# A change to a kernel

A Trainium2 kernel in raw Bass. Each change is traced through the code before it is run; then its result is given, and at the end why.

## The inputs

The reference program's inputs, by name, type and shape:

~~~text
x: float32 [8, 256, 256]
ctx_2048: float32 [8, 1601, 256]
g_xattn: float32 [2]
g_ffn: float32 [2]
L0_xattn_Wq: float32 [256, 256]
L0_xattn_bq: float32 [256]
L0_xattn_Wkv: float32 [256, 512]
L0_xattn_bkv: float32 [512]
L0_xattn_Wp: float32 [256, 256]
L0_xattn_bp: float32 [256]
L0_ffn_W_r: float32 [8, 256]
L0_ffn_b_r: float32 [8]
L0_ffn_W1: float32 [1024, 256]
L0_ffn_b1: float32 [1024]
L0_ffn_W2: float32 [256, 1024]
L0_ffn_b2: float32 [256]
L0_ffn_A1: float32 [8, 8, 256]
L0_ffn_B1: float32 [8, 1024, 8]
L0_ffn_A2: float32 [8, 8, 1024]
L0_ffn_B2: float32 [8, 256, 8]
L1_xattn_wq: float32 [256, 256]
L1_xattn_bq: float32 [256]
L1_xattn_wkv: float32 [512, 256]
L1_xattn_bkv: float32 [512]
L1_xattn_wp: float32 [256, 256]
L1_xattn_bp: float32 [256]
L1_ffn_gate_w: float32 [1024, 256]
L1_ffn_gate_b: float32 [1024]
L1_ffn_val_w: float32 [1024, 256]
L1_ffn_val_b: float32 [1024]
L1_ffn_out_w: float32 [256, 1024]
L1_ffn_out_b: float32 [256]
~~~

## The kernel

This version passes the check below. Parts that the changes do not touch are left out, as marked.

~~~python
from contextlib import ExitStack
import math
import concourse.bass as bass
from concourse import mybir
F32 = mybir.dt.float32
F16 = mybir.dt.float16
BF16 = mybir.dt.bfloat16
ALU = mybir.AluOpType
ACT = mybir.ActivationFunctionType
AX = mybir.AxisListType
RMAX = bass.bass_isa.ReduceOp.max
P = 128
BANK = 512
HEADS = 16
HD = 16
# ... lines 16 to 33 left out
class Shapes:
    def __init__(self, x_shape, ctx_shape):
        self.B, self.LQ, _ = x_shape
# ... lines 37 to 43 left out
        self.KT = 126
        self.KTILES = (self.NK + self.KT - 1) // self.KT
        self.NE = self.KTILES
        self.KLAST = self.NK - (self.KTILES - 1) * self.KT
        assert 0 < self.KLAST <= self.KT and self.KTILES % 2 == 0
# ... lines 49 to 55 left out
        self.VQ = (self.KTILES + 3) // 4
        self.KT1 = (self.LK + P - 1) // P
        self.K1LAST = self.LK - (self.KT1 - 1) * P
def along(ap, axis, n):
    shape = list(ap.shape)
    return ap.unsqueeze(axis).broadcast_to(shape[:axis] + [n] + shape[axis:])
def on_all_rows(vector):
    return vector.rearrange("(a n) -> a n", a=1).broadcast_to([P, vector.shape[0]])
class Kernel:
# ... lines 65 to 67 left out
    def link(self, eng, ins, sem):
        self.count[id(sem)] = self.count.get(id(sem), 0) + 1
        ins.then_inc(sem, 1)
        eng.wait_ge(sem, self.count[id(sem)])
    def sb(self, ctx, name, shape, dt=F32):
        return ctx.enter_context(self.nc.sbuf_tensor(name, shape, dt))
    def sem(self, ctx, name):
        handle = self.sems.enter_context(self.nc.semaphore(name))
        if self.sems is self.early:
            self.early_sems.append(handle)
        return handle
    def build(self):
        nc, sh = self.nc, self.sh
        with ExitStack() as lasting, ExitStack() as ctx:
# ... lines 82 to 86 left out
            self.onesf = self.sb(ctx, "onesf", [P, P])
# ... lines 88 to 105 left out
            self.d_v0 = dram("d_v0", [HEADS + 1, P, sh.VQ * P], F16)
# ... lines 107 to 156 left out
    def layernorm(self, ctx, tag, xn, extra_loads=None):
# ... lines 158 to 160 left out
            def _(sp):
                if extra_loads:
                    extra_loads(sp)
            @block.vector
            def _(v):
                self.norm_sums(v, nm)
                self.norm_apply(v, nm, xn)
            @block.scalar
            def _(a):
                self.norm_root(a, nm)
# ... lines 171 to 184 left out
            def _(pe):
                for b in range(banks):
                    if b >= 8:
                        pe.wait_ge(taken, before + b - 7)
                    for i in range(per):
                        c, t = jobs[per * b + i]
                        last = pe.transpose(bank(b)[:, i * P:(i + 1) * P], src[:, t, c * P:(c + 1) * P], ident[:, :])
                    last.then_inc(full, 1)
            @block.vector
            def _(v):
                for b in range(banks):
                    c, t = jobs[per * b]
                    v.wait_ge(full, before + b + 1)
                    v.tensor_copy(dst[:, c, t * P:(t + per) * P], bank(b)).then_inc(taken, 1)
                v.wait_ge(taken, before + banks)
# ... lines 200 to 204 left out
    def to_tokens(self, tag, srcT, W, rows=D):
# ... lines 206 to 209 left out
            def _(pe):
                for t in range(sh.NT):
                    for c in range(2):
                        ins = pe.matmul(self.PS[:, t // 2, (t % 2) * D:(t % 2 + 1) * D],
                                        srcT[:, c, t * P:(t + 1) * P], W[:, c, :],
                                        start=(c == 0), stop=(c == 1))
                self.link(pe, ins, self.pe)
    def tokens_psum(self):
        return self.PS[:, :, :].rearrange("p b (u d) -> p (b u) d", d=D)[:, 0:self.sh.NT, :]
    def first_queries_second_keys(self):
# ... lines 220 to 227 left out
        with ExitStack() as ctx:
# ... lines 229 to 257 left out
            zeroed, made, ones = self.sem(ctx, "zeroed"), self.sem(ctx, "id_made"), self.sem(ctx, "v1_ones")
# ... lines 259 to 337 left out
            def _(g):
                g.memset(pick[:, :], 0.0).then_inc(zeroed, 1)
                g.memset(self.idf[:, :], 0.0).then_inc(zeroed, 1)
                g.memset(self.idb[:, :], 0.0).then_inc(zeroed, 1)
                g.memset(self.onesf[:, :], 1.0).then_inc(zeroed, 1)
                g.wait_ge(zeroed, 4)
                for i in range(3):
                    g.memset(pick[32 * i:32 * i + 1, :], 1.0).then_inc(zeroed, 1)
                    g.wait_ge(zeroed, 5 + i)
# ... lines 347 to 368 left out
            def _(pe):
# ... lines 370 to 416 left out
                pe.wait_ge(zeroed, 7)
# ... lines 418 to 433 left out
            def _(a):
                def middle(j, m, k0, wd):
                    a.wait_ge(k_rest, j + 1)
                    a.activation(kp[:, m, 1, k0:k0 + wd], kt[:, j % 2, 0:wd], ACT.Copy).then_inc(k_mid, 1)
# ... lines 438 to 448 left out
                def value_tile(b, j, t):
# ... lines 450 to 455 left out
                    a.activation(vv[0:n, slot, t - t0, :, 0:HD], self.PS[0:n, 2 + j % 2, 0:D].rearrange("p (h d) -> p h d", d=HD),
                                 ACT.Copy).then_inc(v_taken, 1)
# ... lines 458 to 476 left out
            def _(v):
# ... lines 478 to 503 left out
                for r in range(NT // 2):
                    v.wait_ge(q_ps, r + 1)
                    v.tensor_tensor(xn[:, 2 * r:2 * r + 2, :], self.PS[:, Q_BANK + r % 4, :].rearrange("p (t d) -> p t d", d=D),
                                    along(bq[:, :], 1, 2), ALU.add).then_inc(q_taken, 1)
# ... lines 508 to 516 left out
                L(v.tensor_tensor(tg, qg, along(st[:, 1, :], 2, HD), ALU.mult))
                L(v.tensor_scalar(ig, tg, ROUND, ROUND, ALU.add, ALU.subtract))
                L(v.tensor_tensor(qg, ig, along(st[:, 0, :], 2, HD), ALU.mult))
# ... lines 520 to 527 left out
    def first_keys(self):
        nc, sh, w = self.nc, self.sh, self.w
        KT, NKT = sh.KT, sh.KTILES
        GT = 2
        NG = NKT // GT
        GW = GT * KT
        self.vctx = ExitStack()
        self.v_raw = self.sb(self.vctx, "v_raw", [P, NKT, D])
        self.v_top = self.sb(self.vctx, "v_top", [P, GT, D])
        with ExitStack() as ctx:
# ... lines 538 to 549 left out
            sk = self.sb(ctx, "k_scales", [P, HEADS, NKT])
# ... lines 551 to 565 left out
            stored = [self.sem(ctx, f"k_stored{i}") for i in range(2)]
            zeroed = self.sem(ctx, "k_zeroed")
# ... lines 568 to 570 left out
            def tiles(g):
                return [(j, min(KT, sh.NK - (g * GT + j) * KT)) for j in range(GT)]
            def spans(g):
                tl = tiles(g)
                return [(slice(0, GT), KT)] if all(n == KT for _, n in tl) else [(slice(j, j + 1), n) for j, n in tl]
            NDMA_OUT = 2 + 1
            @block.sync
            def _(sp):
# ... lines 579 to 587 left out
                def store(g):
                    n = keys(g)
                    sp.wait_ge(kT_ready, g + 1)
                    for c in range(2):
                        sp.dma_start(self.d_k0[:, 8 * c:8 * c + 8, :, g * GW:g * GW + n].rearrange("i h d n -> (h d) i n"),
                                     kT[:, g % 2, :, c, 0:n]).then_inc(stored[g % 2], 16)
                    sp.dma_start(self.d_inv[0:HEADS, :, g * GW:g * GW + n].rearrange("h d n -> (h d) n"),
                                 iT[:, g % 2, 0:n]).then_inc(stored[g % 2], 16)
# ... lines 596 to 605 left out
                sp.dma_start(self.d_sk[:, 0:HEADS, :], sk[:, :, :]).then_inc(stored[0], 16)
                for i in range(2):
                    sp.wait_ge(stored[i], 16 * (NDMA_OUT * ((NG + 1 - i) // 2) + (i == 0)))
            @block.tensor
            def _(pe):
                pe.wait_ge(ld_w, 32)
                pe.wait_ge(zeroed, 10)
                pe.wait_ge(bias_ready, 3)
                def turn(g):
# ... lines 615 to 618 left out
                    for i in range(4):
                        for c in range(2):
                            for j, n in tiles(g):
                                at = ((i % 2) * 2 + c) * GW + j * KT
                                pe.transpose(self.PS[:, 4 + i // 2, :].bitcast(BF16)[:, at:at + KT],
                                             parts[0:KT, g % 2, i, j, c * P:(c + 1) * P], self.idb[0:KT, 0:KT])
                    for j, n in tiles(g):
                        last = pe.transpose(self.PS[0:HEADS * IROWS, 6, :].bitcast(BF16)[:, j * KT:(j + 1) * KT],
                                            ip[0:KT, g % 2, j, :, :].rearrange("p h r -> p (h r)"), self.idb[0:KT, 0:KT])
                    last.then_inc(parts_T, 1)
                for g in range(NG):
# ... lines 630 to 633 left out
                    for y in range(2):
                        for j, n in tiles(g):
                            kv = self.PS[0:n, 2 * (g % 2) + y, j * D:(j + 1) * D]
                            for c in range(2):
                                pe.matmul(kv, cT[:, g % RC, c, j * KT:j * KT + n], W[:, c, y * D:(y + 1) * D],
# ... lines 639 to 646 left out
            def _(g):
                g.memset(pick[:, :], 0.0).then_inc(zeroed, 1)
                g.wait_ge(zeroed, 1)
                for i in range(3):
                    g.memset(pick[32 * i:32 * i + 1, :], 1.0).then_inc(zeroed, 1)
                    g.wait_ge(zeroed, 2 + i)
                g.memset(self.v_raw[:, NKT - 1, :], 0.0).then_inc(zeroed, 1)
                g.memset(self.v_top[:, :, :], 0.0).then_inc(zeroed, 1)
                g.memset(parts[:, :, :, :, :], 0.0).then_inc(zeroed, 1)
                g.memset(ip[:, :, :, :, :], 0.0).then_inc(zeroed, 1)
                g.memset(sk[:, :, :], 1.0).then_inc(zeroed, 1)
                g.memset(kf[:, :, :, :], 0.0).then_inc(zeroed, 1)
                g.wait_ge(zeroed, 10)
# ... lines 660 to 665 left out
                for i in range(NG):
# ... lines 667 to 670 left out
                    for s, n in spans(i):
# ... lines 672 to 674 left out
                        chained(g.tensor_copy(d[:, :, :, 4:6], along(d[:, :, :, 3], 3, 2)))
# ... lines 676 to 680 left out
            def _(v):
                by_head = lambda ap: ap.rearrange("p t (h d) -> p t h d", d=HD)
                v.wait_ge(zeroed, 10)
# ... lines 684 to 692 left out
                def scales(g):
# ... lines 694 to 697 left out
                    for s, n in spans(g):
# ... lines 699 to 706 left out
                        self.link(v, v.tensor_tensor(by_head(tmp[0:n, b, s, :]), by_head(ps), along(rc, 3, HD), ALU.mult), self.dv)
# ... lines 708 to 731 left out
                def scaled(g):
                    b = g % 2
                    for s, n in spans(g):
                        sc = sk[0:n, :, g * GT + s.start:g * GT + s.stop].rearrange("p h t -> p t h")
                        self.link(v, v.tensor_tensor(by_head(kf[0:n, b, s, :]), by_head(parts[0:n, b, INT, s, :]), along(sc, 3, HD), ALU.mult), self.dv)
# ... lines 737 to 744 left out
                    scaled(g)
                    largest(g)
                rest(NG - 1)
                last(NG - 1)
            @block.scalar
            def _(a):
                def high(g):
                    a.wait_ge(to_cast, 2 * g + 1)
                    a.activation(parts[0:KT, g % 2, HI, :, :], kf[0:KT, g % 2, :, :], ACT.Copy).then_inc(cast, 1)
                def middle(g):
                    a.wait_ge(to_cast, 2 * g + 2)
                    for s, n in spans(g):
                        ins = a.activation(parts[0:n, g % 2, MID, s, :], tmp2[0:n, g % 2, s, :], ACT.Copy)
                    ins.then_inc(cast, 1)
                def values(g):
                    a.wait_ge(kv_ready, g + 1)
                    if g >= 2:
                        a.wait_ge(kv_seen, g)
                    for s, n in spans(g):
                        ps = self.PS[0:n, 2 * (g % 2) + 1, :].rearrange("p (t d) -> p t d", d=D)[:, s, :]
                        a.activation(self.v_raw[0:n, g * GT + s.start:g * GT + s.stop, :], ps, ACT.Copy)
                        ins = a.activation(v_abs[0:n, g % 2, s, :], ps, ACT.Abs)
                    ins.then_inc(v_taken, 1)
                def evacuate(g):
                    a.wait_ge(parts_T, g + 1)
                    if g >= 2:
                        a.wait_ge(stored[g % 2], 16 * NDMA_OUT * (g // 2))
                    for i in range(2):
                        a.activation(kT[:, g % 2, 2 * i:2 * i + 2, :, :].rearrange("p i c n -> p (i c n)"),
                                     self.PS[:, 4 + i, :].bitcast(BF16)[:, 0:4 * GW], ACT.Copy).then_inc(self.ac, 1)
                    a.activation(iT[:, g % 2, :], self.PS[0:HEADS * IROWS, 6, :].bitcast(BF16)[:, 0:GW], ACT.Copy).then_inc(self.ac, 1)
                    self.count[id(self.ac)] += 3
                    a.wait_ge(self.ac, self.count[id(self.ac)])
                    a.sem_inc(kT_ready, 1)
                a.wait_ge(zeroed, 10)
                for g in range(NG):
                    if g >= 3:
                        evacuate(g - 3)
                    if g >= 1:
                        high(g - 1)
                    values(g)
                    if g >= 1:
                        middle(g - 1)
                evacuate(NG - 3)
                high(NG - 1)
                middle(NG - 1)
                evacuate(NG - 2)
                evacuate(NG - 1)
    def first_values(self):
        nc, sh = self.nc, self.sh
        NKT, KT, VQ = sh.KTILES, sh.KT, sh.VQ
        HB = HEADS // 4
        with self.vctx, ExitStack() as ctx:
            top = self.sb(ctx, "v_top_T", [P, 2])
            spread = self.sb(ctx, "v_spread", [P, 2, P])
            amx = self.sb(ctx, "v_amx", [P, D])
            rv = self.sb(ctx, "v_r", [P, D])
            vq = self.sb(ctx, "vq", [P, HEADS // 2, NKT, 2 * HD], F16)
            ones = self.sb(ctx, "v_ones", [P, 2], F16)
            cs = self.sb(ctx, "v_cs", [P, 4, HEADS * VQ])
            hl = self.sb(ctx, "v_hl", [P, 2, HEADS * VQ], F16)
            hlT = self.sb(ctx, "v_hlT", [P, 2, HB, P], F16)
            ident = self.sb(ctx, "v_ident", [P, P], F16)
            top_ready, top_turned = self.sem(ctx, "v_top_ready"), self.sem(ctx, "v_top_turned")
            spread_ready, all_max = self.sem(ctx, "v_spread_ready"), self.sem(ctx, "v_all_max")
            zeroed, scaled = self.sem(ctx, "vq_zeroed"), self.sem(ctx, "v_scaled")
            done, stored, sv_stored = self.sem(ctx, "vq_done"), self.sem(ctx, "vq_stored"), self.sem(ctx, "sv_stored")
            summed, sums_taken = self.sem(ctx, "v_summed"), self.sem(ctx, "v_sums_taken")
            turned, ready = self.sem(ctx, "v_sums_turned"), self.sem(ctx, "v_sums_ready")
            block = ctx.enter_context(nc.Block())
            sums = self.PS[:, 0, 0:HEADS * VQ]
            flat = vq[:, :, :, :].rearrange("p h t d -> p h (t d)")
            rows = HB * VQ
            @block.vector
            def _(v):
                L = lambda ins: self.link(v, ins, self.dv)
                L(v.tensor_tensor(self.v_top[:, 0, :], self.v_top[:, 0, :], self.v_top[:, 1, :], ALU.max))
                v.sem_inc(top_ready, 1)
                L(v.memset(cs[:, :, :], 0.0))
                v.wait_ge(top_turned, 1)
                L(v.tensor_reduce(top[:, :], self.PS[:, 2, 0:2 * P].rearrange("p (c k) -> p c k", c=2)[:, :, 0:KT], AX.X, ALU.max))
                for c in range(2):
                    L(v.tensor_scalar(spread[:, c, :], self.idf[:, :], top[:, c:c + 1], None, ALU.mult))
                v.sem_inc(spread_ready, 1)
                v.wait_ge(all_max, 1)
                L(v.tensor_scalar(amx[:, :], self.PS[:, 3, 0:D], 1.0 / 127.0, 1e-8, ALU.mult, ALU.max))
                v.sem_inc(scaled, 1)
                L(v.reciprocal(rv[:, :], amx[:, :]))
# ... lines 833 to 839 stand in the diff
                            v.wait_ge(summed, 1)
                        L(v.tensor_scalar(vq[0:KT, h, :, 0:HD], self.v_raw[0:KT, :, (8 * c + h) * HD:(8 * c + h + 1) * HD],
                                          ROUND, ROUND, ALU.add, ALU.subtract))
                        v.sem_inc(done, 1)
                L(v.tensor_copy(ident[:, :], self.idf[:, :]))
                v.wait_ge(summed, 2)
                last = NKT * 2 * HD - (VQ - 1) * P
                for g, n in (slice(0, VQ - 1), P), (slice(VQ - 1, VQ), last):
                    pick = lambda a: a.rearrange("p (h q) -> p h q", q=VQ)[0:n, :, g]
                    L(v.tensor_scalar(pick(cs[:, 0, :]), pick(sums), -1.0, None, ALU.mult))
                L(v.tensor_scalar(cs[:, 1, :], cs[:, 0, :], 1.0 / 16.0, None, ALU.mult))
                L(v.tensor_scalar(cs[:, 1, :], cs[:, 1, :], ROUND, ROUND, ALU.add, ALU.subtract))
                L(v.tensor_scalar(cs[:, 2, :], cs[:, 1, :], 16.0, None, ALU.mult))
                L(v.tensor_copy(hl[:, 0, :], cs[:, 2, :]))
                L(v.tensor_tensor(hl[:, 1, :], cs[:, 0, :], cs[:, 2, :], ALU.subtract))
                v.sem_inc(sums_taken, 1)
                v.wait_ge(turned, 1)
                L(v.tensor_copy(hlT[0:rows, :, :, :].rearrange("p x b n -> p (x b n)"), self.PS[0:rows, 1, :].bitcast(F16)))
# ... lines 858 to 868 stand in the diff
                ins.then_inc(top_turned, 1)
                pe.wait_ge(spread_ready, 1)
                pe.matmul(self.PS[:, 3, 0:D], self.onesf[:, :], spread[:, :, :].rearrange("p c k -> p (c k)"),
                          start=True, stop=True).then_inc(all_max, 1)
                for c in range(2):
                    for h in range(8):
                        pe.wait_ge(done, 8 * c + h + 1)
                        for q in range(VQ):
                            n = min(P, NKT * 2 * HD - q * P)
                            col = (8 * c + h) * VQ + q
                            ins = pe.matmul(self.PS[0:n, 0, col:col + 1], flat[0:KT, h, q * P:q * P + n], ones[0:KT, 0:1],
                                            start=True, stop=True)
                    ins.then_inc(summed, 1)
                pe.wait_ge(sums_taken, 1)
                for x in range(2):
                    for b in range(HB):
                        ins = pe.transpose(self.PS[0:rows, 1, :].bitcast(F16)[:, (x * HB + b) * P:(x * HB + b + 1) * P],
                                           hl[:, x, b * rows:(b + 1) * rows], ident[:, :])
                ins.then_inc(turned, 1)
# ... lines 888 to 893 stand in the diff
                    for h in range(8):
                        sp.wait_ge(done, 8 * c + h + 1)
                        sp.dma_start(self.d_v0[8 * c + h, 0:KT, 0:W], flat[0:KT, h, :]).then_inc(stored, 16)
                        if c == 0 and h == 0:
# ... lines 898 to 908 stand in the diff
        NE, NM, NC, KT, QC, QT, PIECES = sh.NE, sh.NM, sh.NC, sh.KT, sh.QC, sh.QT, sh.PIECES
        IB = 2 * NC
        LOOPS = HEADS // 2
        RE = 8
        LAG = 4
        AHEAD = 20
        TURN = NE - 4
        SPLIT = NE - 9
        QW = QC // 4
        V_DMAS = 4
        assert IB == 4 and (IB * NE) % RE == 0 and NE % 2 == 0 and (RE - LAG) >= 2
        LN255 = math.log(255.0)
        K_DMAS, Q_DMAS, O_DMAS = 9, 6, 8
        with ExitStack() as ctx:
            PAD = sh.KTILES * KT + P - KT - sh.NK
            Kb = self.sb(ctx, "a_K", [M_ROWS.stop, 2, sh.NK + PAD], BF16)
            Qb = self.sb(ctx, "a_Q", [M_ROWS.stop, 4, QC], BF16)
            Vb = self.sb(ctx, "a_V", [P, 2, sh.KTILES, 2 * HD], F16)
            skb = self.sb(ctx, "a_sk", [P, 2, sh.KTILES])
            sqb = self.sb(ctx, "a_sq", [P, 2, sh.NT])
            e = self.sb(ctx, "a_e", [KT, RE, QC])
            p = self.sb(ctx, "a_p", [P, RE, QC], F16)
            sel = self.sb(ctx, "a_sel", [P, 2 * HD])
            mx = self.sb(ctx, "a_mx", [P, QT * (sh.WHOLE + 1)])
            ms = self.sb(ctx, "a_ms", [P, 4, QT])
            mparts = self.sb(ctx, "a_mparts", [P, QT, P], BF16)
            og = self.sb(ctx, "a_og", [P, 2, QW])
            init = self.sem(ctx, "a_init")
            ld_k = [self.sem(ctx, f"k_loaded{b}") for b in range(2)]
            ld_v = [self.sem(ctx, f"v_loaded{b}") for b in range(2)]
            ld_q = [self.sem(ctx, f"q_loaded{b}") for b in range(4)]
            FIRST = 5
            ld_first, FIRST_LOADED = self.part_loaded, [16 * (self.ctx_loads[i] + 3) for i in range(FIRST)]
            spare = self.sem(ctx, "spare_head_written")
            scores_e, exp_done = self.sem(ctx, "scores_e"), self.sem(ctx, "exp_done")
            rounded = self.sem(ctx, "rounded")
            av_done, scores_m, max_done = (self.sem(ctx, n) for n in ("av_done", "scores_m", "max_done"))
            m_ready, m_split, m_turned, m_rows = (self.sem(ctx, n) for n in ("m_ready", "m_split", "m_turned", "m_rows"))
            gathered, o_stored = self.sem(ctx, "o_gathered"), [self.sem(ctx, f"o_stored{i}") for i in range(2)]
            chain = self.sem(ctx, "m_chain")
            sp_held, pool_held = self.sem(ctx, "sp_held"), self.sem(ctx, "pool_held")
            block = ctx.enter_context(nc.Block())
            LINKS = 5
            def e_bank(i, s):
                return 2 * ((i + s + (s > TURN)) % 2)
            def t_bank(i):
                return 2 * ((i + TURN + 1) % 2)
            O_BANK, M_BANK = 4, 5
            def key_rows(t):
                return sh.KLAST if t == sh.KTILES - 1 else KT
            stream = [("m", 1, j) for j in range(AHEAD, NM)] + [("m", 2, j) for j in range(AHEAD)]
            order, owed = [], []
            at = 0
            for slot in range(2 * NE):
                s, y = divmod(slot, 2)
                order.append(("e", s, y))
                if (s, y) == (TURN, 1):
                    order.append(("turn",))
                while at * 2 * NE < (slot + 1) * len(stream):
                    order.append(stream[at])
                    at += 1
                if y == 1:
                    if s < LAG:
# ... lines 972 to 978 left out
            def _(g):
# ... lines 980 to 991 left out
                def split(it, ii, first=False):
# ... lines 993 to 1004 left out
                    g.tensor_copy(hi, along(ms[:, 2, :], 2, 3)).then_inc(chain, 1)
# ... lines 1006 to 1008 left out
                    g.tensor_copy(mid, along(ms[:, 3, :], 2, 2)).then_inc(chain, 1)
# ... lines 1010 to 1012 left out
                def body(it, i):
                    for s in range(NE):
                        kk = i * NE + s
                        rows = key_rows(s)
                        held(exp_done, it * (IB * NE) + kk + 1)
                        g.tensor_scalar(p[0:rows, kk % RE, :], e[0:rows, kk % RE, :], 1.0, SHIFT,
# ... lines 1019 to 1036 left out
            def load_v(sp, h, b, at):
                r = slice(at * P // V_DMAS, (at + 1) * P // V_DMAS)
                sp.dma_start(Vb[r, b, :, :].rearrange("p t d -> p (t d)"), self.d_v0[h, r, 0:sh.KTILES * 2 * HD]).then_inc(ld_v[b], 16)
# ... lines 1040 to 1123 left out
            def _(pe):
                def e_half(g, i, s, y, first_body):
# ... lines 1126 to 1133 left out
                    last = pe.matmul(self.PS[:, e_bank(i, s) + y, :], Kb[0:E_ROWS, (i // NC) % 2, s * KT:s * KT + P],
# ... lines 1135 to 1204 left out
            def _(a):
                def gather(n, b, o_used):
# ... lines 1207 to 1209 left out
                    a.activation(og[:, b, :], self.PS[:, O_BANK, 0:QW], ACT.Copy).then_inc(gathered, 1)
                def rows(n, b, bank):
                    a.wait_ge(m_turned, n + 1)
                    a.activation(Qb[M_AT:M_AT + IROWS, b, :], self.PS[M_AT:M_AT + IROWS, bank, :].bitcast(BF16),
                                 ACT.Copy).then_inc(m_rows, 1)
                def body(g, i, first_body):
                    n = g * IB + i
                    hb = i // NC
                    for s in range(NE):
# ... lines 1219 to 1225 left out
                        a.activation(e[0:r, kk % RE, :], self.PS[0:r, e_bank(i, s):e_bank(i, s) + 2, :], ACT.Exp,
                                     scale=skb[0:r, hb, s:s + 1]).then_inc(exp_done, 1)
# ... lines 1228 to 1234 left out
                        if s == TURN:
                            rows(n + 1, (i + 1) % 4, t_bank(i))
                a.wait_ge(init, 5)
                rows(0, 0, 2)
# ... lines 1239 to 1279 left out
    def project(self, layer):
# ... lines 1281 to 1283 left out
        with ExitStack() as ctx:
# ... lines 1285 to 1312 left out
            if layer == 0:
                rx = self.sb(ctx, "pr_rows", [P, 2, NT, P])
                spread = self.sem(ctx, "pr_spread")
                with nc.Block() as block:
                    @block.scalar
                    def _(a):
                        a.wait_ge(r_ready, 1)
                        for c in range(2):
                            a.activation(rx[:, c, :, :].rearrange("p t (h d) -> p t h d", d=HD), along(r[:, :, 8 * c:8 * c + 8], 3, HD),
                                         ACT.Copy).then_inc(spread, 1)
                    @block.sync
                    def _(sp):
                        load(sp)
                        sp.wait_ge(ld_w, 48)
                    @block.tensor
                    def _(pe):
                        turn_sums(pe)
                        for c in range(2):
                            pe.wait_ge(spread, c + 1)
                            for t in range(NT):
                                ins = pe.transpose(self.PS[:, 4 * c + t // 4, (t % 4) * P:(t % 4 + 1) * P],
                                                   rx[:, c, t, :], self.idf[:, :])
                            ins.then_inc(turned, 1)
                    @block.vector
                    def _(v):
                        reciprocals(v)
                        v.wait_ge(ld_w, 48)
                        v.wait_ge(ld_o, 32)
                        for c in range(2):
                            v.wait_ge(turned, c + 1)
                            self.link(v, v.scalar_tensor_tensor(out=o[:, c, :], in0=o[:, c, :], scalar=sv[:, c:c + 1],
                                                                in1=self.PS[:, 4 * c:4 * c + 4, :].rearrange("p b n -> p (b n)"),
                                                                op0=ALU.mult, op1=ALU.mult), self.dv)
                with nc.Block() as block:
                    @block.tensor
                    def _(pe):
                        for t in range(NT):
                            for c in range(2):
                                ins = pe.matmul(self.PS[:, t // 2, (t % 2) * D:(t % 2 + 1) * D], o[:, c, t * P:(t + 1) * P], W[:, c, :],
                                                start=(c == 0), stop=(c == 1))
                            if t % 2 == 1:
                                ins.then_inc(full, 1)
                    @block.vector
                    def _(v):
                        for b in range(NT // 2):
                            y, xs = yt[:, b % 2], self.x[:, 2 * b:2 * b + 2, :]
                            v.wait_ge(full, b + 1)
                            self.link(v, v.tensor_tensor(y, self.PS[:, b, :].rearrange("p (t d) -> p t d", d=D), along(bp[:, :], 1, 2),
                                                         ALU.add), self.dv)
                            self.link(v, v.scalar_tensor_tensor(out=xs, in0=y, scalar=self.gates[:, layer:layer + 1], in1=xs,
                                                                op0=ALU.mult, op1=ALU.add), self.dv)
# ... lines 1364 to 1372 left out
            with nc.Block() as block:
                @block.sync
                def _(sp):
                    load(sp)
                    sp.wait_ge(ld_w, 32)
                @block.tensor
                def _(pe):
                    turn_sums(pe)
                    self.turn_int_weight(pe, wi, sw, 1, 2)
                    pe.wait_ge(ld_o, 32)
                    pe.wait_ge(r_ready, 1)
                    pe.wait_ge(self.weight_taken, self.weights)
                    for b in range(NT // 2):
                        for t in (2 * b, 2 * b + 1):
                            for c in range(2):
                                ins = pe.transpose(self.PS[:, b, (t % 2) * D + c * P:(t % 2) * D + (c + 1) * P], o[:, c, t * P:(t + 1) * P],
                                                   self.idf[:, :])
                        ins.then_inc(turned, 1)
                @block.vector
                def _(v):
                    v.wait_ge(ld_w, 32)
                    self.int_weight(v, W, wi, wT, sw, st, self.gates[:, layer:layer + 1], 1, 2)
                    self.link(v, v.tensor_scalar(bp[:, :], bp[:, :], self.gates[:, layer:layer + 1], None, ALU.mult), self.dv)
                    self.link(v, v.tensor_tensor(self.x[:, :, :], self.x[:, :, :], along(bp[:, :], 1, NT), ALU.add), self.dv)
                    reciprocals(v)
                    for b in range(NT // 2):
                        v.wait_ge(turned, b + 1)
                        by_head = lambda ap: ap.rearrange("p t (h d) -> p t h d", d=HD)
                        ts = slice(2 * b, 2 * b + 2)
                        self.link(v, v.tensor_tensor(by_head(ot[:, ts, :]), by_head(self.PS[:, b, :].rearrange("p (t d) -> p t d", d=D)),
                                                     along(r[:, ts, :], 3, HD), ALU.mult), self.dv)
                    self.int_rows(v, ot, oi, sx[:, 0, :], sx[:, 1, :])
            self.transpose_rows("_po", oi, oT, BF16)
            with nc.Block() as block:
                @block.tensor
                def _(pe):
                    for t in range(NT):
                        for c in range(2):
                            ins = pe.matmul(self.PS[:, t // 2, (t % 2) * D:(t % 2 + 1) * D], oT[:, c, t * P:(t + 1) * P], wT[:, c, :],
                                            start=(c == 0), stop=(c == 1))
                        if t % 2 == 1:
                            ins.then_inc(full, 1)
                @block.vector
                def _(v):
                    for b in range(NT // 2):
                        y = yt[:, b % 2]
                        v.wait_ge(full, b + 1)
                        self.link(v, v.tensor_tensor(y, self.PS[:, b, :].rearrange("p (t d) -> p t d", d=D), along(sw[:, :], 1, 2),
                                                     ALU.mult), self.dv)
                        for i in range(2):
                            t = 2 * b + i
                            self.link(v, v.scalar_tensor_tensor(out=self.x[:, t, :], in0=y[:, i, :], scalar=sx[:, 0, t:t + 1],
                                                                in1=self.x[:, t, :], op0=ALU.mult, op1=ALU.add), self.dv)
    def int_rows(self, v, src, dst, scale, recip):
        self.link(v, v.tensor_reduce(scale, src[:, :, :], AX.X, ALU.max, apply_absolute_value=True), self.dv)
        self.link(v, v.tensor_scalar(scale, scale, 1.0 / 127.0, 1e-8, ALU.mult, ALU.max), self.dv)
        self.link(v, v.reciprocal(recip, scale), self.dv)
        self.link(v, v.tensor_tensor(src[:, :, :], src[:, :, :], along(recip, 2, D), ALU.mult), self.dv)
        self.link(v, v.tensor_scalar(dst[:, :, :], src[:, :, :], ROUND, ROUND, ALU.add, ALU.subtract), self.dv)
    def int_weight(self, v, src, ints, turned, rows, st, factor, b0, b1):
# ... lines 1433 to 1439 left out
        self.link(v, v.tensor_copy(rows[:, :], self.PS[:, b1, 0:D]), self.dv)
        v.sem_inc(self.weight_taken, 1)
    def turn_int_weight(self, pe, ints, rows, b0, b1):
# ... lines 1443 to 1447 left out
        pe.matmul(self.PS[:, b1, 0:D], self.onesf[:, :], self.w_spread[:, :, :].rearrange("p c k -> p (c k)"),
                  start=True, stop=True).then_inc(self.weight_turned, 1)
    def qdq_rows(self, v, src, dst, scale, recip, n):
        self.link(v, v.tensor_reduce(scale, src, AX.X, ALU.max, apply_absolute_value=True), self.dv)
        self.link(v, v.tensor_scalar(scale, scale, 1.0 / 127.0, 1e-8, ALU.mult, ALU.max), self.dv)
        self.link(v, v.reciprocal(recip, scale), self.dv)
        self.link(v, v.tensor_tensor(dst, src, along(recip, 2, D), ALU.mult), self.dv)
        self.link(v, v.tensor_scalar(dst, dst, ROUND, ROUND, ALU.add, ALU.subtract), self.dv)
        self.link(v, v.tensor_tensor(dst, dst, along(scale, 2, D), ALU.mult), self.dv)
# ... lines 1457 to 1462 left out
            def _(pe):
                for c in range(2):
                    for t in range(2):
                        last = pe.transpose(self.PS[:, 0, (2 * c + t) * P:(2 * c + t + 1) * P], src[:, t, c * P:(c + 1) * P], self.idf[:, :])
                last.then_inc(full, 1)
            @block.vector
            def _(v):
                v.wait_ge(full, 1)
                self.link(v, v.tensor_copy(dst[:, :, :].rearrange("p c o -> p (c o)"), self.PS[:, 0, :]), self.dv)
    def moe(self):
# ... lines 1473 to 1478 left out
        with ExitStack() as ctx:
# ... lines 1480 to 1493 left out
            with ExitStack() as c1:
# ... lines 1495 to 1554 left out
                def _(g):
                    for i in range(EXPERTS):
                        g.memset(ranks[:, i:i + 1], float(EXPERTS - i)).then_inc(ranked, 1)
                    g.memset(part[:, :], 1.0 / (2 * RANK)).then_inc(ranked, 1)
                @block.scalar
                def _(a):
                    a.wait_ge(shifted, 1)
                    a.activation(pr[:, :, :], pr[:, :, :], ACT.Exp).then_inc(exped, 1)
                    a.wait_ge(turned, 1)
                    for i in range(2):
                        a.activation(zT[:, i * 2 * CH:(i + 1) * 2 * CH], self.PS[:, 4 + 2 * i:6 + 2 * i, :].rearrange("p b n -> p (b n)"),
                                     ACT.Copy).then_inc(z_taken, 1)
                    for c in range(NCH):
                        a.wait_ge(w_ready, c + 1)
                        a.activation(wb[:, :, c * CH:(c + 1) * CH], self.PS[:, 2 * c:2 * c + 2, :], ACT.Copy)
                @block.vector
                def _(v):
                    L = lambda ins: self.link(v, ins, self.dv)
                    e3 = lambda a: along(a, 2, EXPERTS)
                    t3 = lambda a: along(a, 1, NT)
# ... lines 1575 to 1594 left out
                    for k in range(2):
                        L(v.tensor_scalar(mask[k].rearrange("p t (e r) -> p t e r", r=RANK), along(oh[:, k, :, :], 3, RANK),
# ... lines 1597 to 1600 left out
                    for k in range(2):
                        L(v.tensor_tensor(mask[k], mask[k], along(wk[:, k, :], 2, ER), ALU.mult))
# ... lines 1603 to 1670 left out
                def _(a):
                    def gelu(c, f, k):
                        m = c * NF + f
                        a.wait_ge(h_ready[k], m + 1)
                        a.activation(hT[:, c % 2, k, f, :], self.PS[:, m % 3, :], ACT.Gelu_apprx_tanh,
                                     bias=b1[:, f:f + 1]).then_inc(h_done[k], 1)
                    for c in range(NCH):
                        if c >= 2:
                            a.wait_ge(u_ready, c - 1)
                            a.wait_ge(hc_ready, (c - 1) * NF)
                        for f in range(NF):
                            gelu(c, f, 0)
                            if f >= 1:
                                gelu(c, f - 1, 1)
                        gelu(c, NF - 1, 1)
# ... lines 1686 to 1712 left out
    def second_queries(self):
        nc, sh, w = self.nc, self.sh, self.w
        NT = sh.NT
        with ExitStack() as ctx:
# ... lines 1717 to 1734 left out
                def _(v):
                    self.qdq_rows(v, xn[:, :, :], tmp[:, :, :], st[:, 0, :], st[:, 1, :], NT)
                    self.qdq_rows(v, W[:, :, :], Wd[:, :, :], st2[:, 0:2], st2[:, 2:4], 2)
# ... lines 1738 to 1740 left out
            with nc.Block() as block:
                @block.vector
                def _(v):
                    q = xn[:, :, :]
                    self.link(v, v.tensor_tensor(q, self.tokens_psum(), along(bq[:, :], 1, NT), ALU.add), self.dv)
                    self.link(v, v.tensor_scalar(q, q, 0.25, None, ALU.mult), self.dv)
                    self.split3(v, q, parts[:, 0], parts[:, 1], parts[:, 2], tmp[:, :, :])
            stored = self.sem(ctx, "q1_stored")
            for i in range(3):
                self.transpose_rows(f"_q1{i}", parts[:, i], pT, BF16)
                with nc.Block() as block:
                    @block.sync
                    def _(sp):
                        for c in range(2):
                            for b in range(sh.B):
                                sp.dma_start(self.d_q1[i, b, 8 * c:8 * c + 8].rearrange("h d n -> (h d) n"),
                                             pT[:, c, b * sh.LQ:(b + 1) * sh.LQ]).then_inc(stored, 16)
                            sp.dma_start(self.d_q1[i, sh.B, 8 * c:8 * c + 8].rearrange("h d n -> (h d) n"),
                                         pT[:, c, 0:sh.LQ]).then_inc(stored, 16)
                        sp.wait_ge(stored, 32 * (sh.B + 1) * (i + 1))
    def second_attention(self):
# ... lines 1762 to 1765 left out
        NE = KT1
# ... lines 1767 to 1775 left out
        QT = LQ // P
# ... lines 1777 to 1788 left out
        NM = len(pieces)
# ... lines 1790 to 1806 left out
        with ExitStack() as ctx:
# ... lines 1808 to 1849 left out
            def _(sp):
# ... lines 1851 to 1855 left out
                def stored(g, i):
# ... lines 1857 to 1859 left out
                def body(g, i, first_body):
# ... lines 1861 to 1870 left out
                    if i > 0:
                        stored(g, i - 1)
                    elif not first_body:
                        stored(g - 1, IB - 1)
# ... lines 1875 to 1880 left out
                stored(LOOPS - 1, IB - 1)
# ... lines 1882 to 1888 left out
            def _(pe):
# ... lines 1890 to 1907 left out
                def scores(g, i, s, first_body):
# ... lines 1909 to 1913 left out
                    rows = rows_of(s)
                    for j in range(QH):
                        last = pe.matmul(self.PS[0:rows, e_bank(s) + j // 2, (j % 2) * LQ:(j % 2 + 1) * LQ],
                                         Kb[0:ROWS + MROWS, i % SETS, j, s * P:s * P + rows],
                                         Qb[0:ROWS + MROWS, i % SETS, j * LQ:(j + 1) * LQ], start=True, stop=True)
                    last.then_inc(scores_e, 1)
                def av(g, i, s, first_body):
# ... lines 1921 to 1927 left out
                    rows = rows_of(s)
                    for j in range(QH):
                        last = pe.matmul(self.PS[32 * j:32 * j + 32, O_BANK, 0:LQ], Vb[0:rows, i // 4, s, i % 4 * QH + j, :],
                                         e[0:rows, k % RE, j * LQ:(j + 1) * LQ], start=(s == 0), stop=(s == NE - 1),
# ... lines 1932 to 1962 left out
            def _(a):
                def gather(n, b, stores):
# ... lines 1965 to 1967 left out
                    a.activation(og[:, b, :], self.PS[:, O_BANK, 0:LQ], ACT.Copy).then_inc(gathered, 1)
                def rows(n, slot, bank):
                    a.wait_ge(m_turned, n + 1)
                    a.activation(Qb[ROWS:ROWS + MROWS, slot, :], self.PS[ROWS:ROWS + MROWS, bank, :].bitcast(BF16),
                                 ACT.Copy).then_inc(m_rows, 1)
                def body(g, i, first_body):
                    n = g * IB + i
                    for s in range(NE):
# ... lines 1976 to 1982 left out
                        if s == TURN:
                            rows(n + 1, (i + 1) % SETS, T_BANK)
# ... lines 1985 to 1990 left out
                rows(0, 0, 2)
# ... lines 1992 to 2067 left out
    def gated_ffn(self):
# ... lines 2069 to 2071 left out
        with ExitStack() as ctx:
# ... lines 2073 to 2095 left out
            with nc.Block() as block:
                @block.sync
                def _(sp):
                    for i, name in enumerate(srcs):
                        cc = w[name].shape[0] // P
                        sp.dma_start(wf[:, i, :].rearrange("p (c n) -> p c n", c=cc), w[name].rearrange("(c p) n -> p c n", p=P)).then_inc(ld[i], 16)
                    for dst, src in ((gb, "L1_ffn_gate_b"), (vb, "L1_ffn_val_b"), (ob, "L1_ffn_out_b")):
                        sp.dma_start(dst[:, :], on_all_rows(w[src])).then_inc(ld_b, 16)
                    sp.wait_ge(ld_b, 48)
                @block.tensor
                def _(pe):
                    for i in range(3):
                        pe.wait_ge(part, i + 1)
                        pe.matmul(self.PS[:, i, 0:2], self.onesf[:, :], gw[:, i, 0:2], start=True, stop=True).then_inc(summed, 1)
                @block.vector
                def _(v):
# ... lines 2112 to 2127 left out
                    L(v.tensor_tensor(xn[:, :, :], xn[:, :, :], along(st[:, 1, :], 2, D), ALU.mult))
# ... lines 2129 to 2132 left out
                def _(a):
                    self.norm_root(a, nm)
                    a.wait_ge(rounder, 1)
                    for i in range(3):
                        a.wait_ge(scale_ready, i + 1)
                        a.activation(wf[:, i, :], wf[:, i, :], ACT.Identity, bias=rnd[:, 0:1], scale=gw[:, i, 3:4]).then_inc(shifted, 1)
                @block.gpsimd
                def _(g):
                    g.memset(rnd[:, :], ROUND).then_inc(rounder, 1)
                    for i in range(3):
                        g.wait_ge(shifted, i + 1)
                        g.tensor_scalar(wf[:, i, :], wf[:, i, :], ROUND, -1.0, ALU.subtract, ALU.max).then_inc(clipped, 1)
                        g.wait_ge(clipped, 2 * i + 1)
                        g.tensor_scalar(tern[i][:, :], wf[:, i, :], 1.0, None, ALU.min).then_inc(clipped, 1)
                    g.wait_ge(clipped, 6)
# ... lines 2148 to 2150 left out
            with ExitStack() as c2:
                gv_ps, g_taken, v_taken, g_ready, g_act = (self.sem(c2, n) for n in ("gv_ps", "g_taken", "v_taken", "g_ready", "g_act"))
                h_ready, h_turned, hT_ready, o_ps, o_taken = (self.sem(c2, n) for n in ("hq_ready", "hq_turned", "hqT_ready", "fo_ps", "fo_taken"))
                stored = self.sem(c2, "out_stored")
# ... lines 2155 to 2193 left out
                def _(a):
                    def front(t):
                        a.wait_ge(gv_ps, t + 1)
                        if t >= 2:
                            a.wait_ge(h_ready, t - 1)
                        a.activation(vt[:, t % 2, :], self.PS[:, 2:4, :].rearrange("p b n -> p (b n)"), ACT.Copy,
                                     scale=st[:, 2, t:t + 1]).then_inc(v_taken, 1)
                        a.wait_ge(g_ready, t + 1)
                        a.activation(gt[:, t % 2, :], gt[:, t % 2, :], ACT.Silu).then_inc(g_act, 1)
                    front(0)
                    for t in range(NT):
                        if t + 1 < NT:
                            front(t + 1)
                        a.wait_ge(h_turned, t + 1)
                        if t >= 2:
                            a.wait_ge(o_ps, t - 1)
                        a.activation(hT[:, t % 2, :], self.PS[:, 4, :].bitcast(BF16), ACT.Copy).then_inc(hT_ready, 1)
                @block.gpsimd
                def _(g):
                    for t in range(NT):
                        g.wait_ge(v_taken, t + 1)
                        g.tensor_tensor(vt[:, t % 2, :], vt[:, t % 2, :], vb[:, :], ALU.add).then_inc(v_ready, 1)
# ... lines 2216 to 2256 left out
                def _(sp):
                    for t in range(NT):
                        sp.wait_ge(o_ready, t + 1)
                        sp.dma_start(out_v[:, t, :], self.x[:, t, :]).then_inc(stored, 16)
                    sp.wait_ge(stored, 16 * NT)
# ... lines 2262 to 2299 left out
~~~

## The check

Each version is built for the chip and then run in the instruction-level simulator with its race detector on. The run must end, and the outputs must be finite and agree with the reference within bounds. A version can fail by a data race, a semaphore race, a deadlock, NaN or inf, wrong values, a read of memory that it has not written, or a refusal by the build. The simulator fills memory that was never written with NaN and refuses most reads of bytes that still belong to an earlier tile.

## Change 1, to the kernel above

~~~diff
--- before.py
+++ after.py
@@ -833,7 +833,6 @@
                 for c in range(2):
                     w = slice(c * P, (c + 1) * P)
                     L(v.tensor_tensor(self.v_raw[0:KT, :, w], self.v_raw[0:KT, :, w], along(rv[0:KT, w], 1, NKT), ALU.mult))
-                    v.wait_ge(zeroed, 2)
                     for h in range(8):
                         if c == 1:
                             v.wait_ge(stored, 16 * 9)
@@ -858,11 +857,15 @@
                 v.sem_inc(ready, 1)
             @block.gpsimd
             def _(g):
-                g.memset(vq[:, :, :, :], 0.0).then_inc(zeroed, 1)
                 g.memset(ones[:, :], 1.0).then_inc(zeroed, 1)
-                g.wait_ge(zeroed, 2)
+                g.wait_ge(zeroed, 1)
+            @block.scalar
+            def _(a):
+                a.activation(vq[:, :, :, HD:2 * HD].rearrange("p h t d -> p (h t) d"), along(self.onesf[:, 0:HD], 1, HEADS // 2 * NKT),
+                             ACT.Copy, scale=0.0).then_inc(zeroed, 1)
             @block.tensor
             def _(pe):
+                pe.wait_ge(zeroed, 2)
                 pe.wait_ge(top_ready, 1)
                 for c in range(2):
                     ins = pe.transpose(self.PS[:, 2, c * P:(c + 1) * P], self.v_top[:, 0, c * P:(c + 1) * P], self.idf[:, :])
@@ -888,6 +891,7 @@
             @block.sync
             def _(sp):
                 W = NKT * 2 * HD
+                sp.wait_ge(zeroed, 2)
                 sp.wait_ge(scaled, 1)
                 sp.dma_start(self.d_sv.rearrange("(a n) -> a n", a=1), amx[0:1, :]).then_inc(sv_stored, 16)
                 for c in range(2):
@@ -898,11 +902,11 @@
                             sp.dma_start(self.d_v0[HEADS, 0:KT, 0:W], flat[0:KT, 0, :]).then_inc(stored, 16)
                 sp.wait_ge(ready, 1)
                 for x in range(2):
-                    for h in range(HEADS + 1):
-                        b, r = (h // HB, (h % HB) * VQ) if h < HEADS else (0, 0)
-                        sp.dma_start(self.d_v0[h, KT + x, :].rearrange("(q n) -> q n", n=P),
-                                     hlT[r:r + VQ, x, b, :]).then_inc(stored, 16)
-                sp.wait_ge(stored, 16 * (17 + 2 * (HEADS + 1)))
+                    for b in range(HB):
+                        sp.dma_start(self.d_v0[HB * b:HB * b + HB, KT + x, :].rearrange("h (q n) -> h q n", n=P),
+                                     hlT[0:rows, x, b, :].rearrange("(h q) n -> h q n", q=VQ)).then_inc(stored, 16)
+                    sp.dma_start(self.d_v0[HEADS, KT + x, :].rearrange("(q n) -> q n", n=P), hlT[0:VQ, x, 0, :]).then_inc(stored, 16)
+                sp.wait_ge(stored, 16 * (17 + 2 * (HB + 1)))
                 sp.wait_ge(sv_stored, 16)
     def first_attention(self):
         nc, sh = self.nc, self.sh
~~~

### Trace

Step 1. The diff, in order.
- Vector: `v.wait_ge(zeroed, 2)` before the `h` loops is removed.
- GpSimd: the full `vq` memset is removed. The `ones` memset stays, and its wait falls from 2 to 1.
- Scalar: a new block has one activation that writes `vq[:, :, :, HD:2*HD]` from `onesf` with `scale=0.0` and increments `zeroed`.
- Tensor: gains `pe.wait_ge(zeroed, 2)` at the start.
- Sync: gains `sp.wait_ge(zeroed, 2)` at the start.
- Sync tail: 2 × 17 small stores from `hlT` become 2 × (4 + 1), and the final count on `stored` follows.

Step 2. Who writes the bytes of `vq` now? Vector writes `vq[0:KT, h, :, 0:HD]`, so columns 0..15 of each 32, in partitions 0..125. Scalar writes columns 16..31 in all 128 partitions. Partitions 126 and 127 of columns 0..15 are no longer written. The readers are the matmul with `flat[0:KT, h, q*P:q*P+n]` and the stores of `flat[0:KT, h, :]`, both limited to 126 partitions. Every byte read therefore has a writer.

Step 3. Are the two writers of `vq` in conflict once the Vector wait is gone? With fp16 elements, Scalar covers bytes 32..63 of every 64-byte group and Vector covers bytes 0..31. The sets are disjoint, so no order is needed between them. Before the change the memset covered both halves, which is why the wait existed.

Step 4. Do the readers wait for both writers? PE holds at `pe.wait_ge(zeroed, 2)`. The total on `zeroed` is 2, one from the `ones` memset and one from the activation, so 2 means both are complete. PE then waits for `done` at 8*c+h+1, and that increment follows a linked Vector write. Sync holds at 2 on the same semaphore and then on `done`. `ones[0:KT, 0:1]` is read only by PE, after the same wait. These reads are ordered.

Step 5. Is the Scalar operand legal and written? `along(self.onesf[:, 0:HD], 1, HEADS//2*NKT)` has shape [P, 8*NKT, 16] with a zero step in the middle. The output merges h (step NKT*32) and t (step 32) into one dimension of step 32, giving the same shape. Both operands are in SBUF. `onesf` is filled in `first_queries_second_keys`, where `g.memset(self.onesf[:, :], 1.0)` is followed by `g.wait_ge(zeroed, 4)`. It is therefore complete before that GpSimd stream goes on. Copy with a scale also appears in `front`, and 1.0 × 0.0 is 0.

Step 6. Can the new waits close a cycle? GpSimd and Scalar wait for nothing before their increments. PE then needs `top_ready`, which Vector raises after its first op. Vector needs `top_turned` from PE. Sync needs `scaled`, which follows `all_max`. No wait points back at PE or Sync before the `zeroed` increments, so there is no deadlock.

Step 7. What can meet each wait on `zeroed`? The two waits at 2 need both increments, and only two exist. The third is `g.wait_ge(zeroed, 1)`. Its intended partner is the increment of `g.memset(ones[:, :], 1.0)`.

The Scalar activation increments the same semaphore, and nothing orders Scalar against GpSimd inside this block. On one schedule the memset raises it 0→1 and the wait is met by its own memset. On the other, the activation raises it 0→1 first and the wait passes while the memset may still be running. The Trainium skill's overview says the engines run in parallel and synchronise only through semaphores, so program text gives no order here.

Does something else close it? The wait is at 1 with a final total of 2, so it is a partial count on a semaphore with two unordered producers. In the old code both increments came from GpSimd and the wait was for their total, 2. Neither PE's nor Sync's wait at 2 orders the two increments against GpSimd's wait. Data is safe because PE waits for 2, yet the wait itself remains ambiguous. That is a semaphore race by the stated check.

Step 8. The stores and counts. In the c loop, 16 heads plus the spare give 17 stores. Vector's `v.wait_ge(stored, 16 * 9)` for c = 1 covers the 8 + 1 of c = 0. The stores of c = 1 need `done` ≥ 9, which comes only after that wait, so that count is unambiguous. The tail adds 2 × (4 + 1) = 10, giving 27, and `17 + 2 * (HB + 1)` = 27. This agrees.

Step 9. The shapes of the new stores. For block b, the destination is `d_v0[4b:4b+4, KT+x, :]` as [4, VQ, 128]. The source is `hlT[0:4*VQ, x, b, :]` as [4, VQ, 128]. Old head h read partitions (h % 4)*VQ onwards in block h // 4, which is the same mapping. The spare head reads r = 0, b = 0, as before.

The source pattern, however, has dimension 1 stepping one whole partition. The skill's DMA page says that such an SBUF-side pattern builds and runs but mis-addresses on the chip, because the partition comes from dimension 0 only. Would the simulator show it? If it indexes flatly, the data is right. If it follows the chip, each later q lands one more row length (2 × 4 × 128 × 2 = 2048 bytes) past the start, outside `hlT`. The printed lines do not settle that. This is a second fault for hardware, and less certain in the check.

Step 10. Weighing. The ambiguous wait at 1 exists on every build of this version and stands at the start of the block, long before the tail stores. The partition-stepping source is met later and may or may not be noticed. A data race on `vq`, unwritten reads and a deadlock were each closed above. The forecast is a semaphore race on `zeroed`, where GpSimd's wait for 1 can be met by either the memset or the Scalar activation.

Verdict before the run: it fails with a semaphore race (chance of passing: 22 in 100).

### Result

The version was refused by the build.

~~~text
AssertionError: Cannot rearrange SBTensorHandle or PSumTensorHandle across different partitions
  line 2301, in kernel: Kernel(nc, Shapes(x_shape, ctx_shape), w, out).build()
  line 119, in build: self.first_values()
  line 891, in first_values: @block.sync
  line 907, in _: hlT[0:rows, x, b, :].rearrange("(h q) n -> h q n", q=VQ)).then_inc(stored, 16)
~~~

## Trying a fix

Step 9 found the refused source: line 907 splits partitions `0:rows` into h and q. This repair keeps q alone on partitions and gathers b along the row. Step 7's wait at 1 also needs both increments, since Scalar's is ordered after neither it nor the memset.

~~~diff
--- before.py
+++ after.py
@@ -859,5 +859,5 @@
             def _(g):
                 g.memset(ones[:, :], 1.0).then_inc(zeroed, 1)
-                g.wait_ge(zeroed, 1)
+                g.wait_ge(zeroed, 2)
             @block.scalar
             def _(a):
@@ -903,7 +903,7 @@
                 sp.wait_ge(ready, 1)
                 for x in range(2):
-                    for b in range(HB):
-                        sp.dma_start(self.d_v0[HB * b:HB * b + HB, KT + x, :].rearrange("h (q n) -> h q n", n=P),
-                                     hlT[0:rows, x, b, :].rearrange("(h q) n -> h q n", q=VQ)).then_inc(stored, 16)
+                    for r in range(HB):
+                        sp.dma_start(self.d_v0[0:HEADS, KT + x, :].rearrange("(b r) (q n) -> r q b n", r=HB, n=P)[r, :, :, :],
+                                     hlT[r * VQ:(r + 1) * VQ, x, :, :]).then_inc(stored, 16)
                     sp.dma_start(self.d_v0[HEADS, KT + x, :].rearrange("(q n) -> q n", n=P), hlT[0:VQ, x, 0, :]).then_inc(stored, 16)
                 sp.wait_ge(stored, 16 * (17 + 2 * (HB + 1)))
~~~

Each source slice now has shape [VQ, 4, 128] with only q on partitions, and the DRAM view supplies heads r, r+4, r+8 and r+12 in that shape. Ten tail stores remain, so 27 stays right. All waits on `zeroed` now need both increments. The remaining risks are the split-and-permuted DRAM view, the zero-step activation operand, and a fault hidden by the build refusal; each seems small. Chance of passing: 86 in 100.

The patched version passed the check.

The run confirms that the check accepts the regrouped stores; it was not a run on a chip. The patch cures the fault and keeps ten tail stores, each merged one now taking every fourth head. The raised wait makes GpSimd also wait for Scalar's activation at the end of its stream. No run tested that hunk alone, so the race at 1 is not proven. A separate semaphore for the activation would be another place to mend, with PE's and Sync's waits changed to match. Gathering b along the row was a choice, not a must: the old per-head stores also kept q alone on partitions.

## Why change 1 failed

The deciding rule comes from the message: a view of a raw SBUF or PSUM tensor (an `SBTensorHandle` or `PSumTensorHandle`) made with `rearrange` may not divide its partitions over two dimensions. The Trainium skill's page on SBUF states the related operand rule, that partitions come from dim 0 alone. Before the change each store sliced `hlT[r:r + VQ, x, b, :]`, which kept them there. The wait for 1 was never simulated.

On a chip. The build refuses this version, so no program exists and nothing reaches a chip.

The trace in hindsight. Step 9 reached the faulty operand and went wrong on it. It cited "builds and runs but mis-addresses" and then asked only how the simulator would index the pattern. It assumed that the `rearrange` call would be accepted. That skill statement could not show whether this builder takes the call. Its "second fault for hardware" is therefore wrong for this version, which never gets that far. Comparing `hlT`'s shape `[P, 2, HB, P]` with `"(h q) n -> h q n"` shows partitions divided over two dimensions. Step 5's rearrange is different: it merges free dimensions only.

Step 10 then ranked the race first because the faulty source "is met later and may or may not be noticed". That is false: the builder meets this operand while it builds, before any run. Its claim that the wait at 1 "exists on every build of this version" is false too, since no build of it completes.

Step 7's race is a sound suspicion: Scalar's increment is ordered after neither GpSimd's wait for 1 nor the memset that the wait is meant to count. In the patched version the wait is for 2, the total, so no increment is left uncounted.

To carry over. When a change adds a `rearrange` of a raw SBUF or PSUM tensor (an `SBTensorHandle` or `PSumTensorHandle`), as in merging small per-head DMAs, check whether it splits dimension 0 into two dimensions; this builder refuses that, so weigh it before any race that needs a run.
